# A change to a kernel

A Trainium2 kernel in raw Bass. Each change is traced through the code before it is run; then its result is given, and at the end why.

## The inputs

From the reference program:

~~~python
kernel_name = 'mk_gps_d2_gnn_r8_21a7ee'
~~~

The reference program's inputs, by name, type and shape:

~~~text
x: float32 [1250, 512]
src: int32 [20000]
dst: int32 [20000]
edge_attr_8: float32 [20000, 8]
L0_gnn_ln_g: float32 [512]
L0_gnn_ln_b: float32 [512]
L0_gnn_Wq: float32 [512, 512]
L0_gnn_bq: float32 [512]
L0_gnn_Wk: float32 [512, 512]
L0_gnn_bk: float32 [512]
L0_gnn_Wv: float32 [512, 512]
L0_gnn_bv: float32 [512]
L0_gnn_W1: float32 [512, 512]
L0_gnn_b1: float32 [512]
L0_gnn_W2: float32 [512, 512]
L0_gnn_b2: float32 [512]
L0_mix_Wqkv: float32 [1536, 512]
L0_mix_Wout: float32 [512, 512]
L0_mix_bout: float32 [512]
L0_ffn_Wg: float32 [512, 8]
L0_ffn_bg: float32 [8]
L0_ffn_W1: float32 [8, 512, 256]
L0_ffn_b1: float32 [8, 256]
L0_ffn_W2: float32 [8, 256, 512]
L0_ffn_b2: float32 [8, 512]
L1_gnn_W1l: float32 [512, 512]
L1_gnn_b1l: float32 [512]
L1_gnn_W1r: float32 [512, 512]
L1_gnn_W2l: float32 [512, 512]
L1_gnn_b2l: float32 [512]
L1_gnn_W2r: float32 [512, 512]
L1_gnn_ln1_w: float32 [512]
L1_gnn_ln1_b: float32 [512]
L1_gnn_ln2_w: float32 [512]
L1_gnn_ln2_b: float32 [512]
L1_mix_Wq: float32 [512, 512]
L1_mix_Wk: float32 [512, 512]
L1_mix_Wv: float32 [512, 512]
L1_mix_Wo: float32 [512, 512]
L1_mix_bo: float32 [512]
L1_mix_proj: float32 [266, 64]
L1_ffn_Wg: float32 [512, 16]
L1_ffn_bg: float32 [16]
L1_ffn_We: float32 [16, 512, 512]
L1_ffn_be: float32 [16, 512]
~~~

## The kernel

This version passes the check below. Parts that the changes do not touch are left out, as marked.

~~~python
from collections import namedtuple
from contextlib import ExitStack
import concourse.bass as bass
from concourse import mybir
import numpy as np
P = 128
N = 1250
D = 512
E = 20000
H = 8
HD = D // H
NT = 10
NP = NT * P
# ... lines 14 to 16 left out
CH = [(0, 512), (512, 512), (1024, 256)]
EP = 125
ET = E // EP
ST = 176
TILES = 166
BITS = 24
# ... lines 23 to 62 left out
    return c, np.broadcast_to(np.arange(NP, dtype=np.float16), (P, NP)).copy()
class Build:
# ... lines 65 to 67 left out
    def over(self, name, new, shape, dt=F32, words=0):
        return self.nc.alloc_sbuf_tensor_at(f"s{self.stage}_{new}", shape, dt, offset=self.where[name] + 4 * words)
    def tools(self, ctx, sems):
        nc = self.nc
        self.stage = n = self.stage + 1
        def sb(name, shape, dt=F32):
            self.where[name] = -(-nc.sbuf_base // 32) * 32
            return ctx.enter_context(nc.sbuf_tensor(f"s{n}_{name}", shape, dt))
        ps = lambda name, shape, dt=F32: ctx.enter_context(nc.psum_tensor(f"s{n}_{name}", shape, dt))
        self.held = held = []
        ctx.callback(self.clear, held)
        s = namedtuple("Semaphores", sems)(*[self.semaphore(f"{n}_{self.stage}") for n in sems.split()])
        return sb, ps, s
# ... lines 81 to 87 left out
def chain(eng, sem):
    n = [0]
    def link(ins):
        n[0] += 1
        ins.then_inc(sem, 1)
        eng.wait_ge(sem, n[0])
    return link
class Filler:
# ... lines 96 to 103 left out
    def done(self, ins):
        ins.then_inc(self.full, 1)
class Emptier:
# ... lines 107 to 112 left out
    def done(self, ins):
        ins.then_inc(self.free, 1)
    def all_done(self):
        self.eng.wait_ge(self.free, self.n)
def product(nc, dst, lhs, rhs, first=True, last=True):
    for i, (x, y) in enumerate(zip(lhs, rhs)):
        ins = nc.tensor.matmul(dst, x, y, start=first and i == 0, stop=last and i == len(lhs) - 1)
# ... lines 120 to 124 left out
def chunks(w, c0=0, cw=D):
# ... lines 126 to 181 left out
def prepare(b, top):
    nc, a = b.nc, b.a
    psb, _, _ = b.tools(top, "")
    b.cst = psb("cst", [P, 1056 + BITS])
    b.iota_h = psb("iota_h", [P, NP], F16)
# ... lines 187 to 198 left out
    cst = b.cst
# ... lines 200 to 208 left out
    with ExitStack() as ctx:
        sb, ps, s = b.tools(ctx, "cst_in iota_in x_in ids_in ew_in gb_in zeroed stats roots root2 scaled xn tp tp_free onehot "
                                "chain_v counted offs_ps based pairs mm mm_free ids rec_ready pad_ready zero_in "
                                "pad_out kv_sb consts lnb")
        w_in = [b.semaphore(f"w_in{i}") for i in range(2)]
# ... lines 214 to 233 left out
        before = sb("before", [EP, EP], BF16)
# ... lines 235 to 240 left out
        bank = [ps(f"bank{i}", [P, D]) for i in range(8)]
# ... lines 242 to 252 left out
        def _(sp):
            sp.dma_start(ids_i[:, 0, :], a["src"].rearrange("(p t) -> p t", p=EP)).then_inc(s.ids_in, 16)
            sp.dma_start(cst[:, :], a["c_cst"]).then_inc(s.cst_in, 16)
            sp.dma_start(ids_i[:, 1, :], a["dst"].rearrange("(p t) -> p t", p=EP)).then_inc(s.ids_in, 16)
            sp.dma_start(b.R0[:, 0:NT - 1, :], a["x"][0:FULL].rearrange("(t p) d -> p t d", p=P)).then_inc(s.x_in, 16)
            sp.wait_ge(s.zeroed, 1)
# ... lines 259 to 267 left out
            sp.dma_start(b.iota_h[:, :], a["c_iota"]).then_inc(s.iota_in, 16)
# ... lines 269 to 298 left out
        def _(act):
# ... lines 300 to 304 left out
            for k in range(HISTS):
                src = take()
                nc.scalar.activation(hist[:, :, 32 * k:32 * k + 32], src[:HI, :].rearrange("p (t l) -> p l t", t=32),
                                     ACT.Copy).then_inc(s.tp_free, 1)
            act.wait_ge(s.stats, 1)
            nc.scalar.activation(ln[:, 0, :], ln[:, 0, :], ACT.Sqrt).then_inc(s.roots, 1)
            for g in range(TURNS):
                src = take()
                nc.scalar.activation(ohT[:, 8 * g:8 * g + 8, 0:EP],
                                     src[:, :].bitcast(BF16)[:HI + LO, :].rearrange("p (t e) -> p t e", t=8)[:, :, 0:EP],
                                     ACT.Copy).then_inc(s.tp_free, 1)
# ... lines 316 to 323 left out
            for t0, nt in GRP:
                for c in range(KC):
# ... lines 326 to 328 left out
                    nc.scalar.activation(b.xnT[:, c, cols], src[:, 0:nt * P], ACT.Copy).then_inc(s.tp_free, 1)
        @block.vector
        def _(dve):
            link = chain(dve, s.chain_v)
            v = nc.vector
            v.memset(b.R0[96:P, NT - 1, :], 0.0).then_inc(s.zeroed, 1)
# ... lines 335 to 339 left out
            for part in range(4):
# ... lines 341 to 343 left out
                v.tensor_tensor(oh[:EP, t, HI:], hilo[:, 1, t].unsqueeze(2).broadcast_to([EP, QT, LO]),
                                cst[:EP, 256 + HI:256 + HI + LO].unsqueeze(1).broadcast_to([EP, QT, LO]),
                                ALU.is_equal).then_inc(s.onehot, 1)
# ... lines 347 to 379 left out
            v.tensor_tensor(base[1], by_tile, base[0], ALU.subtract).then_inc(s.based, 1)
# ... lines 381 to 387 left out
            def place(g):
                t0 = 12 * g
                nt = sum(k for _, k in GROUPS[g])
                for t, k in GROUPS[g]:
# ... lines 392 to 397 left out
                    v.tensor_tensor(pick[:, 0:k, EP:WB].rearrange("p t (i l) -> p t i l", i=2),
                                    src[:, :, EP:WB].rearrange("p t (i l) -> p t i l", i=2),
                                    oh[:EP, t:t + k, HI:].unsqueeze(2).broadcast_to([EP, k, 2, LO]), ALU.mult).then_inc(s.mm_free, 1)
# ... lines 401 to 431 left out
            v.tensor_copy(lnb[:, :, :], b.cols[:, KC:2 * KC].unsqueeze(2).broadcast_to([P, KC, P])).then_inc(s.lnb, 1)
# ... lines 433 to 442 left out
        def _(pe):
# ... lines 444 to 463 left out
            for g in range(TURNS):
# ... lines 465 to 469 left out
                if g == 7:
                    pe.wait_ge(s.counted, 1)
                    nc.tensor.matmul(totals[:HI, 256:257], cst[:HI, 352:352 + HI], off[:, 0:1], start=True, stop=True)
                    nc.tensor.matmul(totals[:HI, 257:258], cst[:HI, 432:432 + HI], off[:, 0:1], start=True, stop=True).then_inc(s.offs_ps, 1)
                if g == 8:
                    pe.wait_ge(s.pairs, 1)
                    nc.tensor.matmul(totals[:HI, 258:259], cst[:HI, 512:512 + HI], off[:, 3:4], start=True, stop=True)
                    nc.tensor.matmul(totals[0:1, 264:275], off[:, 3:4], cst[:HI, 592:603], start=True, stop=True).then_inc(s.offs_ps, 1)
# ... lines 478 to 508 left out
def linear_attention(b, top):
    nc, a, cst = b.nc, b.a, b.cst
    ident = cst[:, 0:128]
    with ExitStack() as ctx:
        sb, ps, s = b.tools(ctx, "fa fa_free fd fd_free kmax kexp qsub qexp qn v_in krow qT_in ctx_in cv ca "
                                "dst_oh dst_ps dst_sb deg_out deg_in degmax q_in")
        w_in = [b.semaphore(f"mw_in{i}") for i in range(3)]
# ... lines 516 to 535 left out
        WORDS = TILES // BITS + 1
        begin = sb("begin", [1, NT - 1])
        step = b.over("q", "step", [1, WORDS * BITS, NT - 1])
# ... lines 539 to 541 left out
        bank = [ps(f"bank{i}", [P, D]) for i in range(8)]
# ... lines 543 to 567 left out
        def _(pe):
# ... lines 569 to 628 left out
            for m in range(KC):
                pe.wait_ge(s.ctx_in, m + 1)
                for c0, cw in CH:
                    dst = fill_a()
                    nc.tensor.matmul(dst[:, 0:cw], cx[:, m, :], qT[:, m, c0:c0 + cw], start=True, stop=True).then_inc(s.fa, 1)
# ... lines 634 to 636 left out
        def _(act):
            n = [0]
            def empty(out, shape, sem):
# ... lines 640 to 644 left out
                nc.scalar.activation(out, src, ACT.Copy).then_inc(s.fa_free, 1)
# ... lines 646 to 674 left out
        def _(dve):
# ... lines 676 to 688 left out
            nc.vector.tensor_tensor(oh_lo[:EP, :, :], hilo[:, 1, :].unsqueeze(2).broadcast_to([EP, ET, LB]),
                                    cst[:EP, 128:128 + LB].unsqueeze(1).broadcast_to([EP, ET, LB]),
                                    ALU.is_equal).then_inc(s.dst_oh, 1)
# ... lines 692 to 704 left out
            for t in range(NT):
                dve.wait_ge(s.fd, t + 1)
                link(nc.vector.tensor_reduce(hm[:, t, 0, :], heads(bank[4 + t % 4][:, :]), AX.X, ALU.max))
                nc.vector.tensor_tensor(heads(q[:, t, :]), heads(bank[4 + t % 4][:, :]), each(hm[:, t, 0, :]),
                                        ALU.subtract).then_inc(s.qsub, 1)
# ... lines 710 to 716 left out
            for m in range(KC):
                dve.wait_ge(s.fd, NT + m + 1)
                nc.vector.scalar_tensor_tensor(out=cx[:, m, :], in0=bank[4 + (NT + m) % 4][:, 0:P], scalar=rsum[:, m:m + 1],
                                               in1=cst[:, 656:784], op0=ALU.mult, op1=ALU.mult).then_inc(s.ctx_in, 1)
# ... lines 721 to 728 left out
def groups_of(b, pe):
    at = pe.alloc_register()
# ... lines 731 to 734 left out
        yield t, pe.snap(at, min_val=0, max_val=NT - 1)
    pe.free_register(at)
def edge_scores(b, top):
    nc, a = b.nc, b.a
    psb, _, _ = b.tools(top, "")
    b.AT = psb("AT", [P, NT, NP], F32R)
    b.AT_dram = nc.dram_tensor("AT_dram", (P, NT, NP), F32).ap()
    b.vals = psb("vals", [P, NT, D])
    b.den = psb("den", [P, NT, 3 * H])
# ... lines 744 to 749 left out
    b.recs = psb("recs", [P, ST, RW])
    b.W = psb("W", [P, ST, H])
# ... lines 752 to 754 left out
    with ExitStack() as ctx:
        QUADS = -(-TILES // 4)
        sb, ps, s = b.tools(ctx, "loaded loaded1 identb ids idsT dist away ohT qe prod red wv_in vs vs_free v_sb")
# ... lines 758 to 770 left out
        V_FROM, V_EVERY = 12, 3
# ... lines 772 to 774 left out
        recs, W, cst = b.recs, b.W, b.cst
# ... lines 776 to 778 left out
        def _(sp):
            by_lane = b.rec_dram.rearrange("(p t) w -> p t w", p=P)
            sp.dma_start(recs[:, 0:KB, :], by_lane[:, 0:KB, :]).then_inc(s.loaded, 16)
            sp.dma_start(recs[:, KB:ST, :], by_lane[:, KB:ST, :]).then_inc(s.loaded1, 16)
# ... lines 783 to 805 left out
        def _(act):
            def one_hots(v):
                w = P * len(quad(v))
                act.wait_ge(s.dist, v + 1)
                nc.scalar.activation(away[v % 2][:, 0:w], psD[v % 2][:, 0:w], ACT.Square, bias=cst[:, 603:604], scale=-1.0).then_inc(s.away, 1)
# ... lines 811 to 813 left out
                nc.scalar.activation(ohT[v % 2][:, 0:w], away[v % 2][:, 0:w], ACT.Relu, bias=cst[:, 129:130], scale=-1.0).then_inc(s.ohT, 1)
            act.wait_ge(s.ids, 1)
            nc.scalar.activation(idsT[:, :], psD[1][0:QUADS, :], ACT.Copy).then_inc(s.idsT, 1)
# ... lines 817 to 819 left out
        def _(dve):
            nc.vector.tensor_copy(b.identb[:, :], cst[:, 0:128]).then_inc(s.identb, 1)
# ... lines 822 to 840 left out
            for t in range(TILES):
                k, rest = divmod(t - V_FROM - V_EVERY * KC, V_EVERY * KC)
# ... lines 843 to 852 left out
            dve.wait_ge(s.red, TILES)
        @block.tensor
        def _(pe):
# ... lines 856 to 870 left out
            for v in range(QUADS):
# ... lines 872 to 874 left out
                for i in quad(v):
# ... lines 876 to 882 left out
                    if (t - V_FROM) % V_EVERY == 0 and 0 <= k <= NT:
# ... lines 884 to 888 left out
                        ins = nc.tensor.matmul(psV[k % 2][:, :], lhs, wv[:, c, :], start=(c == 0), stop=(c == KC - 1))
                        if c == KC - 1:
                            ins.then_inc(s.vs, 1)
def edge_softmax(b, top):
    nc, cst = b.nc, b.cst
    G = ST // 16
    VB = 8
    b.ring = top.enter_context(ExitStack())
    psb, _, _ = b.tools(b.ring, "")
    b.vbuf = [psb(f"vbuf{i}", [P, D]) for i in range(VB)]
    b.v_arrived = [b.semaphore(f"v_in{i}") for i in range(VB)]
    with ExitStack() as ctx:
        sb, ps, s = b.tools(ctx, "c srep_s tpw tps evac ends sel selc carried squared minus back spread tb fin less fw fw_free row1")
# ... lines 902 to 907 left out
        M = [b.over("AT", f"M{q}", [P, G, P], F32, q * G * P) for q in range(2)]
        X = sb("X", [P, 4, G])
        Y = sb("Y", [H, 4, ST])
        nf = sb("nf", [H, ST])
        cf = sb("cf", [H, ST + 2])
        mc = sb("mc", [H, 2, ST])
        UV = sb("UV", [H, 2, ST + 2])
# ... lines 915 to 917 left out
        bank = [ps(f"sb{i}", [P, D]) for i in range(8)]
        W, recs = b.W, b.recs
        ident = cst[:, 0:128]
        flat = lambda x: x[:, :, :].rearrange("p g e -> p (g e)")
        by_group = lambda g0, g1: W[:, :, :].rearrange("p (t g) h -> p t (g h)", t=16)[:, :, g0 * H:g1 * H]
        third = lambda n: (4 * n, min(4 * n + 4, G))
        block = ctx.enter_context(nc.Block())
        @block.sync
        def _(sp):
            sp.wait_ge(s.back, 1)
            sp.dma_start(LRb[:, :, :].rearrange("p q g -> p (q g)"), LR[:, :, :, :].rearrange("h t q g -> h t (q g)")).then_inc(s.spread, 16)
        @block.vector
        def _(dve):
            link = chain(dve, s.c)
            v = nc.vector
            v.tensor_copy(srep[:, :, :, :], recs[:, 0:ST, 3].rearrange("p (t g) -> p g t", t=16).unsqueeze(2).broadcast_to([P, G, H, 16])).then_inc(s.srep_s, 1)
            v.scalar_tensor_tensor(out=Wg[:, :, :, :].rearrange("p g h t -> p t (g h)"), in0=W[:, :, :].rearrange("p (t g) h -> p t (g h)", t=16),
                                   scalar=SCALE, in1=recs[:, 0:ST, 4:RW],
# ... lines 936 to 939 left out
            v.memset(UV[:, 1, ST:ST + 1], -BIG)
            v.memset(cf[:, 0:1], -BIG)
            link(v.memset(cf[:, ST:ST + 1], -BIG))
# ... lines 943 to 954 left out
            link(v.tensor_tensor(mc[:, 0, 1:ST], Y[:, 2, 1:ST], Y[:, 3, 0:ST - 1], ALU.not_equal))
            link(v.tensor_scalar(cf[:, 1:ST], mc[:, 0, 1:ST], -BIG, None, ALU.mult))
            v.scalar_tensor_tensor(out=mc[:, 0, :], in0=nf[:, :], scalar=-BIG, in1=cf[:, 0:ST], op0=ALU.mult, op1=ALU.add)
            v.scalar_tensor_tensor(out=mc[:, 1, :], in0=nf[:, :], scalar=-BIG, in1=cf[:, 1:ST + 1], op0=ALU.mult, op1=ALU.add)
# ... lines 959 to 961 left out
            v.tensor_tensor_scan(UV[:, 0, 1:ST + 1], mc[:, 0, :], Y[:, 1, :], -BIG, ALU.add, ALU.max)
            link(v.tensor_tensor_scan(UV[:, 1, 0:ST][:, ::-1], mc[:, 1, ::-1], Y[:, 0, ::-1], -BIG, ALU.add, ALU.max))
            by_tile = lambda x: x.rearrange("h (t g) -> h t g", t=16)
            v.tensor_tensor(LR[:, :, 0, :], by_tile(UV[:, 0, 0:ST]), by_tile(cf[:, 0:ST]), ALU.add)
            link(v.tensor_tensor(LR[:, :, 1, :], by_tile(UV[:, 1, 1:ST + 1]), by_tile(cf[:, 1:ST + 1]), ALU.add))
            v.engine_nop().then_inc(s.back, 1)
            dve.wait_ge(s.minus, 2)
            dve.wait_ge(s.spread, 16)
# ... lines 970 to 977 left out
            def subtract(n):
                g0, g1 = third(n)
                dve.wait_ge(s.fin, n + 1)
                v.tensor_tensor(by_group(g0, g1), Wg[:, g0:g1, :, :].rearrange("p g h t -> p t (g h)"),
                                bank[3 + n][:, 0:(g1 - g0) * P].rearrange("p (x t) -> p t x", t=16), ALU.subtract).then_inc(s.less, 1)
            carry(0)
            carry(1)
            subtract(0)
            carry(2)
            subtract(1)
            subtract(2)
        @block.gpsimd
        def _(pool):
            nc.gpsimd.tensor_copy(b1[:, :, :], b.cols[:, 8:8 + KC].unsqueeze(2).broadcast_to([P, KC, P])).then_inc(s.row1, 1)
            for t in range(VB):
# ... lines 993 to 1029 left out
        @block.scalar
        def _(act):
            for which, dst in ((0, flat(Ft)), (1, Wt)):
                for n in range(3):
                    w = (min(4 * n + 4, G) - 4 * n) * P
                    act.wait_ge(s.tps, 3 * which + n + 1)
                    nc.scalar.activation(dst[:, 4 * n * P:4 * n * P + w], bank[3 * which + n][:, 0:w], ACT.Copy).then_inc(s.evac, 1)
            fw = Emptier(act, bank[6:8], s.fw, s.fw_free)
            def folded(out):
                src = fw.take()
                fw.done(nc.scalar.activation(out, src[:, :], ACT.Copy))
            act.wait_ge(s.evac, 3)
            act.wait_ge(s.selc, 1)
            nc.scalar.activation(Y[:, 2:4, :].rearrange("h q (t g) -> h q t g", t=16),
                                 bank[1][:H, 0:16 * 2 * G].rearrange("h (t q g) -> h q t g", t=16, q=2), ACT.Copy).then_inc(s.carried, 1)
            for q, e in ((0, 0), (1, P - 1)):
                for g in range(G):
                    last = nc.scalar.activation(M[q][:, g, :], Ft[:, g, :], ACT.Square, bias=Ft[:, g, e:e + 1], scale=-1.0)
                last.then_inc(s.squared, 1)
                act.wait_ge(s.squared, q + 1)
                nc.scalar.activation(M[q][:, :, :], M[q][:, :, :], ACT.Copy, scale=-BIG).then_inc(s.minus, 1)
                folded(b.w12[:, q, :])
            folded(b.w12[:, 2, :])
            for n in range(3):
                g0, g1 = third(n)
                act.wait_ge(s.less, n + 1)
                nc.scalar.activation(by_group(g0, g1), by_group(g0, g1), ACT.Exp).then_inc(s.tpw, 1)
            folded(b.w12[:, 3, :])
            folded(b.b12[:, :])
            act.wait_ge(s.tpw, 3)
def gather_values(b, t):
    k = t % len(b.vbuf)
    b.nc.gpsimd.indirect_dma_start(out=b.vbuf[k][:, :], out_offset=None, in_=b.v_dram,
                                   in_offset=bass.IndirectOffsetOnAxis(ap=b.recs[:, t, 2:3].bitcast(I32), axis=0)
                                   ).then_inc(b.v_arrived[k], 16)
def weigh(nc, b, t):
    by_head = b.vals[:, t, :].rearrange("p (h d) -> p h d", h=H)
    return nc.vector.tensor_tensor(by_head, by_head, b.den[:, t, 0:H].unsqueeze(2).broadcast_to([P, H, HD]), ALU.mult)
# ... lines 1068 to 1074 stand in the diff
        sb("parts", [P, 3 * KC * D])
        b.where_parts = b.where["parts"]
        part_of = lambda i, n, dt: b.over("parts", n, [P, KC, D], dt, i * KC * D)
        w12h, woh, wo, wol = part_of(0, "w12h", F32R), part_of(1, "woh", F32R), part_of(2, "wo", F32), part_of(2, "wol", F32R)
        w12l = b.over("w12", "w12l", [P, KC, D], F32R)
# ... lines 1080 to 1093 stand in the diff
        def _(sp):
# ... lines 1095 to 1101 stand in the diff
            for t in range(VB, TILES):
                pool.wait_ge(made[t % 2], (t - VB) // 2 + 1)
                gather_values(b, t)
        @block.vector
# ... lines 1106 to 1133 stand in the diff
            nc.vector.tensor_tensor(wol[:, :, :], wo[:, :, :], woh[:, :, :], ALU.subtract)
            rden = b.den[:, :, 0:H]
            dve.wait_ge(s.kept, 2 * NT)
            link(nc.vector.tensor_tensor(rden, rden, b.den[:, :, H:2 * H], ALU.add))
            link(nc.vector.scalar_tensor_tensor(out=rden, in0=rden, scalar=1e-16, in1=b.den[:, :, 2 * H:3 * H], op0=ALU.add, op1=ALU.add))
            link(nc.vector.reciprocal(rden, rden))
            for t in range(2):
                link(weigh(nc, b, t))
        @block.tensor
        def _(pe):
            for t, g in groups_of(b, pe):
                i, u = t % 2, t // 2
# ... lines 1146 to 1155 stand in the diff
        def _(act):
            def clear(j):
                for k, w in enumerate(WIDE):
                    last = nc.scalar.activation(acc[:, j % 2, k, 0:w], zeros[:, 0:w], ACT.Copy)
                last.then_inc(s.ready, 1)
            act.wait_ge(s.zeroed, 1)
            clear(0)
            clear(1)
            for j in range(NT):
                if j == 1:
                    nc.scalar.activation(w12h[:, :, :], b.w12[:, :, :], ACT.Copy).then_inc(s.w12h, 1)
                    act.wait_ge(s.wo_in, 16)
                    nc.scalar.activation(woh[:, :, :], wo[:, :, :], ACT.Copy).then_inc(s.woh, 1)
                if j < NT - 1:
                    end = act.value_load(b.starts[0:1, j + 1:j + 2], min_val=1, max_val=TILES)
                    act.wait_ge(s.used, end)
# ... lines 1172 to 1190 stand in the diff
    b.mid.close()
def expert_in(sp, b, e):
    sp.dma_start(b.wall[:, e, 0:2 * D].rearrange("p (c n) -> p c n", c=KC), row_chunks(b.a["L0_ffn_W1"][e])).then_inc(b.wall_in, 16)
    sp.dma_start(b.wall[:, e, 2 * D:4 * D].rearrange("p (c n) -> p c n", c=2), row_chunks(b.a["L0_ffn_W2"][e])).then_inc(b.wall_in, 16)
def expert_of(eng, words, regs, k):
    eng.reg_mov(regs[k % 3], (words[k // 7] >> (3 * (k % 7))) & (EXP0 - 1))
    return eng.snap(regs[k % 3], min_val=0, max_val=EXP0 - 1)
def block_in(nc, b, k, out, x_in):
    nc.gpsimd.indirect_dma_start(out=out, out_offset=None, in_=b.x_rows,
                                 in_offset=bass.IndirectOffsetOnAxis(ap=b.rows[:, k:k + 1], axis=0)).then_inc(x_in[k % 4], 16)
def attention_out(b, top):
    nc, a, cst = b.nc, b.a, b.cst
    ident = cst[:, 0:128]
    b.route = top.enter_context(ExitStack())
    psb, _, _ = b.tools(b.route, "")
    b.wall = psb("wall", [P, EXP0, 4 * D])
    b.rows = b.over("den", "rows", [P, BLOCKS], I32, 128)
    b.experts = b.over("den", "experts", [P, 4], I32, 160)
    b.b1 = psb("b1", [P, EXP0, HID0])
    b.x_rows = nc.dram_tensor("x_rows", (NP, D), F32).ap()
    b.wall_in = b.semaphore("wall_in")
    with ExitStack() as ctx:
        sb, ps, s = b.tools(ctx, "fa fa_free fd fd_free fv fv_half fv_free lg lg_free pf pf_free b_in listed routed g_in normed biased stats sd scaled xf cv cp "
                                "consts expd shifted sums hot inv rows stored kept wo_used mixh mixl vTl")
        EARLY = 4
        assert b.where["wall"] + 4 * EARLY * 4 * D == b.where_parts
        w12h, w12l, woh, wol = b.w12h, b.w12l, b.woh, b.wol
        vTh, vTl = ([b.over("wall", f"{n}{i}", [P, KC, P], F32R, 7 * 4 * D + (2 * k + i) * D) for i in range(2)] for k, n in enumerate(("vTh", "vTl")))
        sb("gap", [P, 112])
        sb("wr_in", [P, 3 * D])
        b.wl = b.over("w12", "wl", [P, KC, D])
        wr_in = b.over("wr_in", "wr_rest", [P, 3, D])
        b.wr = [b.over("b12", "wr_first", [P, D])[:, :]] + [wr_in[:, i, :] for i in range(3)]
        bias, bout = b.over("wr_in", "bias", [P, 1, D]), b.over("b1", "bout", [P, D])
        mixh, mixl = b.over("wr_in", "mixh", [P, KC, P], F32R, D), b.over("xnT", "mixl", [P, KC, NP], F32R)
        wg, bg = sb("wg", [P, KC, EXP0]), sb("bg", [P, EXP0])
        place, both = sb("place", [P, EXP0]), sb("both", [P, NT, EXP0], BF16)
        lgs, top8, chosen = b.over("wr_in", "lgs", [P, NT, EXP0], F32, 2 * D + 80), sb("top8", [P, NT, 8]), sb("chosen", [P, 2])
# ... lines 1229 to 1236 left out
        b.pos, b.best = b.over("den", "pos", [P, NT, 2], I32), b.over("den", "best", [P, NT, 2], F32, 24)
        b.comb = b.over("den", "comb", [P, NT, EXP0], F32, 48)
# ... lines 1239 to 1248 left out
        bank = [ps(f"bank{i}", [P, D]) for i in range(8)]
        _, _, z = b.tools(ctx, "xt xts hid hb gel ht hts sec ysb wl_in")
        XB, YB = 4, 3
        x_in = [b.semaphore(f"x_in{i}") for i in range(XB)]
        y_out = [b.semaphore(f"y_out{i}") for i in range(YB)]
        over = lambda name, shape, words: b.over("xnT", name, shape, F32, words)
# ... lines 1255 to 1264 left out
        each = lambda x, nt: x.unsqueeze(2).broadcast_to([P, nt, EXP0])
        col = lambda x, nt: x.broadcast_to([P, nt, EXP0])
        block = ctx.enter_context(nc.Block())
        @block.sync
        def _(sp):
# ... lines 1270 to 1276 left out
            sp.dma_start(b.b1[:, :, :].rearrange("p e n -> p (e n)"), a["L0_ffn_b1"].rearrange("e n -> (e n)").unsqueeze(0).broadcast_to([P, EXP0 * HID0])
                         ).then_inc(b.wall_in, 16)
            for t in range(NT):
# ... lines 1280 to 1284 left out
                sp.dma_start(b.x_rows[t * P:(t + 1) * P, :], vals[:, t, :]).then_inc(s.kept if t < 6 else s.stored, 16)
# ... lines 1286 to 1297 left out
        def _(pool):
            link = chain(pool, s.cp)
            def mixed(t):
# ... lines 1301 to 1305 left out
                nc.gpsimd.tensor_tensor(mixl[:, :, t * P:(t + 1) * P], x, mixh[:, :, :], ALU.subtract).then_inc(s.mixl, 1)
# ... lines 1307 to 1316 left out
            pool.wait_ge(s.kept, 16 * 6)
            pool.wait_ge(s.stored, 16 * (NT - 6))
# ... lines 1319 to 1325 left out
        def _(dve):
            link = chain(dve, s.cv)
            v = nc.vector
            pidx, iota, e8 = cst[:, 603:604], cst[:, 128:256], cst[:, 784:792]
# ... lines 1330 to 1336 left out
            def low(t):
# ... lines 1338 to 1340 left out
                turned_v.done(v.tensor_tensor(vTl[t % 2][:, :, :], src[:, :].rearrange("p (c n) -> p c n", c=KC), vTh[t % 2][:, :, :],
                                              ALU.subtract))
# ... lines 1343 to 1376 left out
            def places(t0, t1):
                n, m = slice(2 * t0, 2 * t1), 2 * (t1 - t0)
                if t0 == 0:
                    dve.wait_ge(s.kept, 16 * 6)
# ... lines 1381 to 1432 left out
            v.tensor_tensor(in_block[:, :, :], wide(hi[:, 1, :], 2 * NT, NB), iota[:, 0:NB].unsqueeze(1).broadcast_to([P, 2 * NT, NB]),
                            ALU.is_equal).then_inc(s.hot, 1)
# ... lines 1435 to 1449 left out
            v.tensor_tensor(lgs[:, :, :], lgs[:, :, :], top8[:, :, 0:1].broadcast_to([P, NT, EXP0]), ALU.subtract).then_inc(s.shifted, 1)
# ... lines 1451 to 1481 left out
        def _(act):
# ... lines 1483 to 1504 left out
            def turned_x(k):
# ... lines 1506 to 1508 left out
                nc.scalar.activation(xT[k % 2][:, :, :], xTb[k % 2][:, :].rearrange("p (c n) -> p c n", c=KC), ACT.Copy).then_inc(z.xts, 1)
# ... lines 1510 to 1514 left out
            def turned_h(k):
# ... lines 1516 to 1518 left out
                nc.scalar.activation(hT[k % 2][:, :, :], hTb[k % 2][:, 0:HID0].rearrange("p (c n) -> p c n", c=2), ACT.Copy).then_inc(z.hts, 1)
# ... lines 1520 to 1529 left out
        def _(pe):
# ... lines 1531 to 1543 left out
            def counts(t):
# ... lines 1545 to 1553 left out
            for t in range(NT + 2):
# ... lines 1555 to 1560 left out
                if t < NT:
# ... lines 1562 to 1564 left out
                    product(nc, dst[:, :], xh + xl + xh, chunks(woh) * 2 + chunks(wol), last=False).then_inc(s.wo_used, 1)
# ... lines 1566 to 1636 left out
def sage(b, top):
    nc, a, cst = b.nc, b.a, b.cst
    ident = cst[:, 0:128]
    with ExitStack() as ctx:
        sb, ps, s = b.tools(ctx, "fa fa_free fy fy_half fy_free fd fd_free stats sd scaled xn z_in hn hw hb h1 cv  "
# ... lines 1642 to 1653 left out
        xT_in = [b.semaphore(f"xT_in{i}") for i in range(len(CH))]
# ... lines 1655 to 1657 left out
        bank = [ps(f"bank{i}", [P, D]) for i in range(8)]
        R0, xn, xnT, AT = b.R0, b.vals, b.xnT, b.AT
        GB = 4
        g_in = [b.semaphore(f"g_in{i}") for i in range(GB)]
# ... lines 1662 to 1681 left out
        A32 = b.over("AT", "A32", [P, NT, NP])
# ... lines 1683 to 1685 left out
        def _(sp):
# ... lines 1687 to 1689 left out
            with sp.If(few == 0):
                sp.dma_start(A32[:, :, :], b.AT_dram).then_inc(s.at_in, 16)
            for i in range(2):
# ... lines 1693 to 1700 left out
                else:
                    sp.wait_ge(s.acc, 4)
# ... lines 1703 to 1711 left out
            for i, (c0, cw) in enumerate(CH):
                sp.dma_start(xnT[:, :, c0:c0 + cw], xT_dram[:, :, c0:c0 + cw]).then_inc(xT_in[i], 16)
# ... lines 1714 to 1716 left out
        def _(pe):
# ... lines 1718 to 1784 left out
            for t in range(NT):
                pe.wait_ge(s.xl, min(t // 4, len(CH) - 1) + 1)
# ... lines 1787 to 1789 left out
        def _(act):
# ... lines 1791 to 1795 left out
            def h_in(t):
# ... lines 1797 to 1799 left out
                nc.scalar.activation(xf[:, :, :], src[:, :].rearrange("p (c n) -> p c n", c=KC), ACT.Copy).then_inc(s.xf, 1)
# ... lines 1801 to 1809 left out
            nc.scalar.activation(b2_hi[:, :], b2[:, :], ACT.Copy).then_inc(s.b_hi, 1)
            for n, (t0, nt) in enumerate(GRP):
                act.wait_ge(s.cbt, n + 1)
                nc.scalar.activation(combT[:, t0 * P:(t0 + nt) * P], bank[6 + n % 2][:E3, 0:nt * P], ACT.Copy).then_inc(s.cbs, 1)
# ... lines 1814 to 1820 left out
            for layer, rows in ((0, h), (1, xn)):
# ... lines 1822 to 1828 left out
                for t in range(NT + 1):
# ... lines 1830 to 1840 left out
                    if layer and t in (2, 3):
                        act.wait_ge(s.wv_in, 16)
                        for c in range(2 * t - 4, 2 * t - 2):
                            nc.scalar.activation(wvh[:, c, :], wv[:, c, :], ACT.Copy).then_inc(s.wvh, 1)
                    if layer and 4 <= t < 4 + len(CH):
                        act.wait_ge(xT_in[t - 4], 16)
                        c0, cw = CH[t - 4]
                        nc.scalar.activation(xh[:, :, c0:c0 + cw], xnT[:, :, c0:c0 + cw], ACT.Copy).then_inc(s.xh, 1)
            fv = Emptier(act, bank[6:8], s.fv, s.fv_free)
            for t in range(NT):
# ... lines 1851 to 1854 left out
                if t in (1, 2):
                    for c in range(2 * t - 2, 2 * t):
                        nc.scalar.activation(wkh[:, c, :], wk[:, c, :], ACT.Copy).then_inc(s.wkh, 1)
        @block.vector
        def _(dve):
# ... lines 1860 to 1865 left out
            v.tensor_tensor(comb3[:, :, EXP0:2 * EXP0], b.comb[:, :, :], comb3[:, :, 0:EXP0], ALU.subtract).then_inc(s.c24, 1)
# ... lines 1867 to 1873 left out
            def h_low(t):
# ... lines 1875 to 1877 left out
                v.tensor_tensor(xlo[t % 2][:, :, :], xf[:, :, :], xhi[t % 2][:, :, :], ALU.subtract).then_inc(s.xlo, 1)
# ... lines 1879 to 1887 left out
            def expert_sums(t):
                for k in range(2):
                    n = 2 * t + k
                    dve.wait_ge(g_in[n % GB], 16 * (n // GB + 1))
                    if k:
                        dve.wait_ge(s.acc, n)
                    v.scalar_tensor_tensor(out=R0[:, t, :], in0=yg[n % GB], scalar=b.best[:, t, k:k + 1], in1=R0[:, t, :],
                                           op0=ALU.mult, op1=ALU.add).then_inc(s.acc, 1)
                dve.wait_ge(s.acc, 2 * t + 2)
# ... lines 1897 to 1906 left out
            for layer, out in ((0, h), (1, xn)):
# ... lines 1908 to 1914 left out
                for t in range(NT + 3):
# ... lines 1916 to 1923 left out
                    if layer and 5 <= t < 5 + len(CH):
                        c0, cw = CH[t - 5]
                        dve.wait_ge(s.xh, t - 4)
                        v.tensor_tensor(xl[:, :, c0:c0 + cw], xnT[:, :, c0:c0 + cw], xh[:, :, c0:c0 + cw], ALU.subtract).then_inc(s.xl, 1)
                    if layer and t in (3, 4):
                        for c in range(2 * t - 6, 2 * t - 4):
                            dve.wait_ge(s.wvh, c + 1)
                            v.tensor_tensor(wvl[:, c, :], wv[:, c, :], wvh[:, c, :], ALU.subtract).then_inc(s.wvl, 1)
# ... lines 1932 to 1943 left out
            for c in range(KC):
                dve.wait_ge(s.wkh, c + 1)
                v.tensor_tensor(wkl[:, c, :], wk[:, c, :], wkh[:, c, :], ALU.subtract).then_inc(s.wkl, 1)
        @block.gpsimd
        def _(pool):
            for n in range(2 * NT):
                if n >= GB:
                    pool.wait_ge(s.acc, n - GB + 1)
# ... lines 1952 to 1954 left out
            def w_low(c):
                pool.wait_ge(s.whi, c + 1)
                if c < KC:
                    nc.gpsimd.tensor_tensor(wll[:, c, :], wl[:, c, :], wlh[:, c, :], ALU.subtract).then_inc(s.wll, 1)
                else:
                    nc.gpsimd.tensor_tensor(wrl[c - KC], wr[c - KC], wrh[:, c - KC, :], ALU.subtract).then_inc(s.wrl, 1)
# ... lines 1961 to 1981 left out
def performer(b, top):
    nc, a, cst = b.nc, b.a, b.cst
# ... lines 1984 to 1987 left out
    with ExitStack() as ctx:
        sb, ps, s = b.tools(ctx, "w_in whs wls wos p_in p_zero ones_in bo biased cv "
# ... lines 1990 to 2016 left out
        kmax, kb, qmax, qb, den, rd = (sb(n, [P, NT, H]) for n in ("kmax", "kb", "qmax", "qb", "den", "rd"))
# ... lines 2018 to 2041 left out
        bank = [banks[:, i, :] for i in range(8)]
        sums = bank[6][:, 64:64 + 2 * KC].rearrange("p (c t) -> p c t", c=KC)
        acc = b.over("E0", "acc", [P, D], F32, KC * D)
# ... lines 2045 to 2051 left out
        def _(sp):
            W = ("L1_mix_Wq", "L1_mix_Wo")
            sp.wait_ge(s.p_zero, 1)
            for i in range(2):
                sp.dma_start(pj[i * HD:(i + 1) * HD, i, :], a["L1_mix_projT"]).then_inc(s.p_in, 16)
# ... lines 2057 to 2059 left out
            sp.wait_ge(s.used, NT)
            for i in range(2):
                if i:
                    sp.wait_ge(s.wls, i)
                sp.dma_start(wst[:, :, :], row_chunks(a[W[i]])).then_inc(s.w_in, 16)
# ... lines 2065 to 2068 left out
            for c in range(KC):
                sp.dma_start(wes[:, c, :], w[:, bass.ds(e, 1), c, :]).then_inc(we_in[c], 16)
            sp.dma_start(be[:, :], a["L1_ffn_be"][bass.ds(e, 1), :].broadcast_to([P, D])).then_inc(s.be_in, 16)
# ... lines 2072 to 2076 left out
        def _(pool):
            g = nc.gpsimd
            g.memset(pj[:, :, :], 0.0).then_inc(s.p_zero, 1)
            def split(i):
                pool.wait_ge(s.w_in, 16 * (i + 1))
                g.tensor_copy(WH[i + 1][:, :, :], wst[:, :, :]).then_inc(s.whs, 1)
                pool.wait_ge(s.whs, i + 1)
                g.tensor_tensor(WL[i + 1][:, :, :], wst[:, :, :], WH[i + 1][:, :, :], ALU.subtract).then_inc(s.wls, 1)
# ... lines 2085 to 2095 left out
            pool.wait_ge(s.used, NT)
# ... lines 2097 to 2108 left out
            g.tensor_tensor(acc[:, :], xf[:, 0, :], xf[:, 1, :], ALU.add).then_inc(s.added, 1)
            for t in range(2, NT - 1):
                pool.wait_ge(s.xf, t + 1)
                pool.wait_ge(s.added, t - 1)
                g.tensor_tensor(acc[:, :], acc[:, :], xf[:, t, :], ALU.add).then_inc(s.added, 1)
# ... lines 2114 to 2120 left out
        def _(pe):
# ... lines 2122 to 2164 left out
            for n in range(2 * NT):
# ... lines 2166 to 2170 left out
                last.then_inc(s.used, 1)
# ... lines 2172 to 2200 left out
            for k in range(len(GH) + 3):
                dashes(k, (0, 1, 2))
                if k >= 3:
# ... lines 2204 to 2211 left out
                    last.then_inc(s.used, 1)
# ... lines 2213 to 2266 left out
        def _(act):
            f = nc.scalar.activation
            fs = Emptier(act, bank[0:4], s.fs, s.fs_free)
            def transposed(nsq):
                for k in range(KC * len(CH)):
# ... lines 2272 to 2275 left out
                    f(sq[k % 2][:, 0:cw], src[:, 0:cw], ACT.Square, scale=NORM).then_inc(s.sqs, 1)
# ... lines 2277 to 2280 left out
            for n in range(NT * H // 2):
                t, p = divmod(n, H // 2)
                if not by_dve(n):
                    act.wait_ge(s.km, n + 1)
                    f(dash[NT * (p // 2) + t][:valid(t), 2 * (p % 2):2 * (p % 2) + 2, :], twin[n % 3][:valid(t)], ACT.Copy).then_inc(s.km_act, 1)
            def contexts(r):
                act.wait_ge(s.used, (r + 1) * NT)
                for h in range(4):
                    f(cT[:VW, 4 * r + h, :], bank[4 * r + h][:VW, 0:M], ACT.Copy).then_inc(s.ctx_in, 1)
# ... lines 2290 to 2308 left out
            for k in range(len(GH) + 3):
# ... lines 2310 to 2317 left out
                if k >= 3:
                    t0, nt, h = GH[k - 3]
                    if h % 2:
                        act.wait_ge(s.used, 2 * NT + k - 2)
                        f(xh[:, h // 2, t0 * P:(t0 + nt) * P], bank[6 + ((k - 3) // 2) % 2][:, 0:nt * P], ACT.Copy).then_inc(s.oq_half, 1)
                if 2 <= k < len(GH) + 2:
                    t0, nt, h = GH[k - 2]
                    if k >= 4:
                        act.wait_ge(s.used, 2 * NT + k - 3)
# ... lines 2327 to 2493 left out
~~~

## The check

Each version is built for the chip and then run in the instruction-level simulator with its race detector on. The run must end, and the outputs must be finite and agree with the reference within bounds. A version can fail by a data race, a semaphore race, a deadlock, NaN or inf, wrong values, a read of memory that it has not written, or a refusal by the build. The simulator fills memory that was never written with NaN and refuses most reads of bytes that still belong to an earlier tile.

## Change 1, to the kernel above

~~~diff
--- before.py
+++ after.py
@@ -1068,7 +1068,7 @@
 def edge_sums(b, top):
     nc = b.nc
     with ExitStack() as ctx:
-        sb, ps, s = b.tools(ctx, "zeroed made0 made1 oh0 oh1 used ready kept counts rounded stored split cv wo_in w12h woh")
+        sb, ps, s = b.tools(ctx, "zeroed made0 made1 oh0 oh1 used ready kept counts rounded stored split spread cv wo_in w12h woh")
         vbuf, arrived, VB = b.vbuf, b.v_arrived, len(b.vbuf)
         made, oh_s = (s.made0, s.made1), (s.oh0, s.oh1)
         zeros = sb("zeros", [P, D])
@@ -1080,14 +1080,19 @@
         b.w12h, b.w12l, b.woh, b.wol = w12h, w12l, woh, wol
         ohf = [sb(f"ohf{i}", [P, P]) for i in range(2)]
         ohb = [ohf[i][:, :].bitcast(BF16)[:, 1::2] for i in range(2)]
-        ohd = [sb(f"ohd{i}", [P, NP], BF16) for i in range(2)]
+        RING, DW = 4, NP + 32
+        ohd = sb("ohd", [P, RING, DW], BF16)
         vw = [sb(f"vw{i}", [P, D]) for i in range(2)]
         PART = ST // 8
         W3 = [sb(f"W3_{i}", [P, PART, 3 * H], BF16) for i in range(2)]
         rest = sb("rest", [P, PART, H])
-        A32 = [sb(f"A32_{i}", [P, NP]) for i in range(2)]
+        A32 = sb("A32_0", [P, NP]), b.over("AT", "A32_1", [P, NP], F32, (NT - 1) * NP)
+        home = lambda j: A32[j % 2 if j < NT - 1 else 0]
         acc = ps("acc", [P, 2, 4, D])
         WIDE = (512, 512, 256 + 3 * H, D)
+        SPAN = ST // 16
+        w_ps = [acc[:, 0, 2, 288 + i * SPAN * H:288 + (i + 1) * SPAN * H].rearrange("p (t h) -> p t h", h=H) for i in range(2)]
+        iota_ps = acc[:, 1, 2, 288:288 + P]
         recs, W = b.recs, b.W
         block = ctx.enter_context(nc.Block())
         @block.sync
@@ -1095,7 +1100,7 @@
             sp.dma_start(wo[:, :, :], row_chunks(b.a["L0_mix_WoutT"])).then_inc(s.wo_in, 16)
             for j in range(NT):
                 sp.wait_ge(s.counts, 3 * (j + 1))
-                sp.dma_start(b.AT_dram[:, j, :], A32[j % 2][:, :]).then_inc(s.stored, 16)
+                sp.dma_start(b.AT_dram[:, j, :], home(j)[:, :]).then_inc(s.stored, 16)
                 sp.wait_ge(s.stored, 16 * (j + 1))
         @block.gpsimd
         def _(pool):
@@ -1106,28 +1111,44 @@
         def _(dve):
             link = chain(dve, s.cv)
             nc.vector.memset(zeros[:, :], 0.0).then_inc(s.zeroed, 1)
-            def split(k):
+            def split(k, step):
                 w, w3 = W[:, k * PART:(k + 1) * PART, :], W3[k % 2]
-                if k >= 2:
-                    dve.wait_ge(s.used, (k - 1) * PART)
-                link(nc.vector.tensor_copy(w3[:, :, 0:H], w))
-                link(nc.vector.tensor_tensor(rest[:, :, :], w, w3[:, :, 0:H], ALU.subtract))
-                link(nc.vector.tensor_copy(w3[:, :, H:2 * H], rest[:, :, :]))
-                nc.vector.tensor_tensor(w3[:, :, 2 * H:3 * H], rest[:, :, :], w3[:, :, H:2 * H],
-                                        ALU.subtract).then_inc(s.split, 1)
-                dve.wait_ge(s.split, k + 1)
+                if step:
+                    dve.wait_ge(s.split, 4 * k + step)
+                if step == 0:
+                    ins = nc.vector.tensor_copy(w3[:, :, 0:H], w)
+                elif step == 1:
+                    ins = nc.vector.tensor_tensor(rest[:, :, :], w, w3[:, :, 0:H], ALU.subtract)
+                elif step == 2:
+                    ins = nc.vector.tensor_copy(w3[:, :, H:2 * H], rest[:, :, :])
+                else:
+                    ins = nc.vector.tensor_tensor(w3[:, :, 2 * H:3 * H], rest[:, :, :], w3[:, :, H:2 * H], ALU.subtract)
+                ins.then_inc(s.split, 1)
+            def spread(n):
+                nc.vector.tensor_copy(w_ps[n % 2], W[:, n * SPAN:(n + 1) * SPAN, :]).then_inc(s.spread, 1)
+            link(nc.vector.tensor_copy(iota_ps, b.cst[:, 128:256]))
+            spread(0)
+            for step in range(4):
+                split(0, step)
             for t in range(TILES):
                 i, u = t % 2, t // 2
-                if t % PART == 0:
-                    split(t // PART)
+                k, at = divmod(t, PART)
+                if (k + 1) * PART < TILES and at % 4 == 3 and at < 16:
+                    split(k + 1, at // 4)
+                if t % SPAN == 6 and (t // SPAN + 1) * SPAN < TILES:
+                    spread(t // SPAN + 1)
                 if t >= 2:
                     dve.wait_ge(s.used, t - 1)
-                nc.vector.tensor_scalar(ohd[i][:, :], b.iota_h[:, :], recs[:, t, 1:2], None, ALU.is_equal)
-                nc.vector.tensor_scalar(ohf[i][:, :], b.cst[:, 128:256], recs[:, t, 0:1], None, ALU.is_equal).then_inc(oh_s[i], 1)
+                if i == 0:
+                    dve.wait_ge(s.split, 4 * (k + 1))
+                    nc.vector.tensor_copy(ohd[:, t % RING:t % RING + 2, NP:NP + 3 * H], W3[k % 2][:, at:at + 2, :])
+                nc.vector.tensor_scalar(ohd[:, t % RING, 0:NP], b.iota_h[:, :], recs[:, t, 1:2], None, ALU.is_equal)
+                nc.vector.tensor_scalar(ohf[i][:, :], iota_ps, recs[:, t, 0:1], None, ALU.is_equal).then_inc(oh_s[i], 1)
                 dve.wait_ge(arrived[t % VB], 16 * (t // VB + 1))
+                dve.wait_ge(s.spread, t // SPAN + 1)
                 nc.vector.tensor_tensor(vw[i][:, :].rearrange("p (h d) -> p h d", h=H),
-                                        vbuf[t % VB][:, :].rearrange("p (h d) -> p h d", h=H),
-                                        W[:, t, :].unsqueeze(2).broadcast_to([P, H, HD]), ALU.mult).then_inc(made[i], 1)
+                                        w_ps[t // SPAN % 2][:, t % SPAN, :].unsqueeze(2).broadcast_to([P, H, HD]),
+                                        vbuf[t % VB][:, :].rearrange("p (h d) -> p h d", h=H), ALU.mult).then_inc(made[i], 1)
             dve.wait_ge(s.w12h, 1)
             nc.vector.tensor_tensor(w12l[:, :, :], b.w12[:, :, :], w12h[:, :, :], ALU.subtract)
             dve.wait_ge(s.woh, 1)
@@ -1146,10 +1167,8 @@
                 into = lambda k, w: acc[:, bass.ds(g & 1, 1), k, 0:w].rearrange("p s w -> p (s w)") if t else acc[:, 0, k, 0:w]
                 pe.wait_ge(s.ready, g + 1)
                 pe.wait_ge(oh_s[i], u + 1)
-                for k, (c0, cw) in enumerate(CH):
-                    nc.tensor.matmul(into(k, cw), ohb[i], ohd[i][:, c0:c0 + cw], start=False, stop=False, skip_group_check=True)
-                den = acc[:, bass.ds(g & 1, 1), 2, 256:256 + 3 * H].rearrange("p s w -> p (s w)") if t else acc[:, 0, 2, 256:256 + 3 * H]
-                nc.tensor.matmul(den, ohb[i], W3[t // PART % 2][:, t % PART, :], start=False, stop=False, skip_group_check=True)
+                for k, c0, cw in ((2, 1024, 256 + 3 * H), (0, 0, 512), (1, 512, 512)):
+                    nc.tensor.matmul(into(k, cw), ohb[i], ohd[:, t % RING, c0:c0 + cw], start=False, stop=False, skip_group_check=True)
                 pe.wait_ge(made[i], u + 1)
                 nc.tensor.matmul(into(3, D), ohf[i][:, :], vw[i][:, :], start=False, stop=False, skip_group_check=True).then_inc(s.used, 1)
         @block.scalar
@@ -1172,19 +1191,19 @@
                 else:
                     act.wait_ge(s.used, TILES)
                 if j >= 2:
-                    act.wait_ge(s.stored, 16 * (j - 1))
-                    act.wait_ge(s.rounded, j - 1)
+                    act.wait_ge(s.stored, 16 * (j - 1 if j < NT - 1 else j))
+                    act.wait_ge(s.rounded, j - 1 if j < NT - 1 else j)
                 pV, pA = acc[:, j % 2, 3, :], acc[:, j % 2, :, :]
                 for out, src in ((b.vals[:, j, :], pV), (b.den[:, j, :], pA[:, 2, 256:256 + 3 * H])):
                     nc.scalar.activation(out, src, ACT.Copy).then_inc(s.kept, 1)
                 for k, (c0, cw) in enumerate(CH):
-                    nc.scalar.activation(A32[j % 2][:, c0:c0 + cw], pA[:, k, 0:cw], ACT.Copy).then_inc(s.counts, 1)
+                    nc.scalar.activation(home(j)[:, c0:c0 + cw], pA[:, k, 0:cw], ACT.Copy).then_inc(s.counts, 1)
                 if j + 2 < NT:
                     act.wait_ge(s.kept, 2 * (j + 1))
                     act.wait_ge(s.counts, 3 * (j + 1))
                     clear(j + 2)
                 act.wait_ge(s.counts, 3 * (j + 1))
-                nc.scalar.activation(b.AT[:, j, :], A32[j % 2][:, :], ACT.Copy).then_inc(s.rounded, 1)
+                nc.scalar.activation(b.AT[:, j, :], home(j)[:, :], ACT.Copy).then_inc(s.rounded, 1)
             act.wait_ge(s.kept, 2 * NT)
             act.wait_ge(s.rounded, NT)
     b.ring.close()
~~~

### Trace

1. Hunks in order.
- The semaphore list gains `spread`.
- `ohd` becomes one ring [P, 4, 1312] BF16.
- The second A32 moves over AT row 9, and `home(j)` selects between the two.
- `w_ps` takes two [P, 11, 8] areas in `acc[:, 0, 2, 288:464]`, and `iota_ps` takes `acc[:, 1, 2, 288:416]`.
- The sync store uses `home(j)`.
- DVE: `split` is cut into steps, `spread` is added, and the one-hot and `vw` operands change.
- PE: four matmuls plus one become three plus one, with k=2 issued first.
- ACT: waits at j = 9 are raised, and `home` is used.

2. Constants. TILES = 166, ST = 176, PART = 22, SPAN = 11, 3H = 24. `w_ps` spans 288 to 288+176 = 464 of 512, and `iota_ps` spans 288 to 416. The accumulators use 0 to 280 (`WIDE[2]` = 256+24). There is no byte overlap. `acc` is [P, 2, 4, 512] fp32, eight banks: `w_ps` is in bank 2 and `iota_ps` in bank 6, the same banks that `into(2, 280)` writes for slots 0 and 1.

3. Space: `ohd` goes from 2·2560 = 5120 B to 4·2624 = 10496 B, and removing one A32 saves 5120 B. The net growth is 256 B per partition. The total cannot be formed from the printed lines. `parts` is allocated before `ohd`, so the later `where_parts` assertion is not moved by this.

4. `split` counts. Block 0 gives 4 increments up front. During block k, at = 3, 7, 11, 15 run steps 0 to 3 of block k+1, while (k+1)·22 < 166, so through block 7. Step s of block k waits for 4k+s, which is exactly the number issued before it. At even t, `dve.wait_ge(s.split, 4 * (k + 1))` is met: t = 0 needs 4, t = 22 needs 8 (issued by t = 15), t = 154 needs 32. No hang arises.

5. Is W3 overwritten while read? The old wait on `s.used` protected the PE's read of W3. The PE now reads only `ohd`, so W3's sole reader is the DVE copy. Block k+1's step 0 runs at at = 3, after the last reader of block k−1, at t = 22k−2. Through the intervening `s.used` waits that reader's tile has passed the PE. `rest` is rewritten at step 1, behind waits that cover the earlier step 3. Both close.

6. Ring. At even t the copy fills columns 1280:1304 of slots t%4 and t%4+1. For t = 4 these are slots 0 and 1, last read by tiles 0 and 1; `dve.wait_ge(s.used, t - 1)` is 3, so tiles 0 to 2 are complete. At t = 164, at = 10, the copy takes W3 rows 10:12 into slots 0 and 1. Tile 165 uses slot 1. The PE reads 1024:1304, all written; 1304:1312 is never read. `oh_s` is raised by the later DVE instruction, as it was for the old `ohd`.

7. `spread` counts. `spread(0)` is up front, then n = t//11+1 at t = 6, 17, ..., up to n = 15 (165 < 166), giving 16 increments. Tile 165 waits for 165//11+1 = 16. The slice for n = 15 is W[165:176], inside ST. The area n%2 was last read by tile 11(n−1)−1, seven tiles before the rewrite; the `s.used` wait chain through `made` covers that read. The byte order is sound.

8. A32 over AT. Odd j through 7 use AT row 9; j = 8 and j = 9 use A32_0. At j = 8 the waits are stored ≥ 112 and rounded ≥ 7, which cover j = 6. At j = 9 they are stored ≥ 144 and rounded ≥ 9, covering j = 8's use of A32_0 and j = 7's use of row 9 before `b.AT[:, 9, :]` is written. Rows 0 to 8 written earlier do not touch row 9. This closes.

9. Operand rules. `vw` has one PSUM input and one SBUF input, and `ohf` has one PSUM input with a pointer scalar. DVE writes to PSUM are fp32. The PE outputs are 280 and 512 columns, each in one bank. All matmuls use `start=False`, so no matmul in this loop clears bits; ACT seeds zero, which is safe either way. These are legal.

10. Question: are the two engines kept apart per bank? The Trainium skill's PSUM page says that two different engines accessing one bank and quadrant at the same time collide even at disjoint columns, with nothing arbitrating. Tile 0: DVE issues `ohf` with `.then_inc(oh_s[i], 1)`. The PE wakes on `pe.wait_ge(oh_s[i], u + 1)` (`ready` is 1 after `clear(0)`) and first issues k = 2, a 280-column write into bank 2, partitions 0 to 127. DVE meanwhile waits for `arrived` and `spread`, neither of which involves this matmul, and reads `w_ps` in bank 2. The only later meeting point is `made`, which the PE takes after all three one-hot matmuls. So nothing orders DVE's read of bank 2 against the PE's write of bank 2.

11. Does some other wait separate them? For tile t the DVE's `used` wait covers tiles up to t−2 only. Tile t−1's matmuls and t's one-hot matmuls remain unordered with DVE's read of `w_ps`. With values already prefetched into `vbuf`, the read follows `ohf` closely, right where the k = 2 matmul runs. For odd g, the same holds between the PE's bank 6 write and the `iota_ps` read of the next tile.

12. ACT as well: after `zeroed`, `clear(0)` and `clear(1)` write banks 2 and 6 while DVE runs `tensor_copy(iota_ps, ...)` and `spread(0)` there, with no wait between. Later, ACT evacuates bank 2 of a finished slot 0 while DVE goes on reading `w_ps` for slot 1's tiles. Before the change DVE touched no `acc` bank in the printed loop, and ACT and the PE alternated slots through `ready` and `used`.

13. Weighing: counts, ring reuse, the A32 overlay and operand rules all hold, and bytes never overlap. The unordered sharing of banks 2 and 6 among DVE, PE and ACT is repeated at every tile and starts in the prologue. The forecast is a PSUM bank conflict; the doubt is whether the detector judges by bank or only by bytes, in which case the version would be expected to pass.

Verdict before the run: it fails with a data race (chance of passing: 42 in 100).

### Result

The version failed with a data race.

~~~text
PsumBankConflict: PSUM bank conflict (core 0): Activation WRITE(s11_acc) and the earlier DVE WRITE(s11_acc) both use PSUM bank 6, partitions 0-31, and nothing orders them: the earlier instruction is DVE instruction #819 and engine Activation is only synchronized with DVE instructions through #818.
Prior Instruction I-8559 : DVE TensorCopy out=[dt.float32@s11_acc_set+3360:[[4096, 128], [1, 128]]] in=[dt.float32@s1_cst_set+128:[[1080, 128], [1, 128]]]  update:S[cv_11]++1
Current Instruction I-16750 : ACT Activation out=[dt.float32@s11_acc_set+3072:[[4096, 128], [1, 280]]] in=[dt.float32@s11_zeros_set:[[512, 128], [1, 280]], 0, 1, 0] func=ActivationFunctionType.Copy 
~~~

## Trying a fix

Step 12 found this: `clear(1)` writes bank 6 (Activation, offset 3072, 280 columns) unordered after DVE #819, the `iota_ps` copy at offset 3360. `w_ps` repeats it in bank 2. `acc` fills all eight banks, so both operands must stay in SBUF, with `spread` gone.

~~~diff
--- before.py
+++ after.py
@@ -1069,5 +1069,5 @@
     nc = b.nc
     with ExitStack() as ctx:
-        sb, ps, s = b.tools(ctx, "zeroed made0 made1 oh0 oh1 used ready kept counts rounded stored split spread cv wo_in w12h woh")
+        sb, ps, s = b.tools(ctx, "zeroed made0 made1 oh0 oh1 used ready kept counts rounded stored split cv wo_in w12h woh")
         vbuf, arrived, VB = b.vbuf, b.v_arrived, len(b.vbuf)
         made, oh_s = (s.made0, s.made1), (s.oh0, s.oh1)
@@ -1091,7 +1091,4 @@
         acc = ps("acc", [P, 2, 4, D])
         WIDE = (512, 512, 256 + 3 * H, D)
-        SPAN = ST // 16
-        w_ps = [acc[:, 0, 2, 288 + i * SPAN * H:288 + (i + 1) * SPAN * H].rearrange("p (t h) -> p t h", h=H) for i in range(2)]
-        iota_ps = acc[:, 1, 2, 288:288 + P]
         recs, W = b.recs, b.W
         block = ctx.enter_context(nc.Block())
@@ -1125,8 +1122,4 @@
                     ins = nc.vector.tensor_tensor(w3[:, :, 2 * H:3 * H], rest[:, :, :], w3[:, :, H:2 * H], ALU.subtract)
                 ins.then_inc(s.split, 1)
-            def spread(n):
-                nc.vector.tensor_copy(w_ps[n % 2], W[:, n * SPAN:(n + 1) * SPAN, :]).then_inc(s.spread, 1)
-            link(nc.vector.tensor_copy(iota_ps, b.cst[:, 128:256]))
-            spread(0)
             for step in range(4):
                 split(0, step)
@@ -1136,6 +1129,4 @@
                 if (k + 1) * PART < TILES and at % 4 == 3 and at < 16:
                     split(k + 1, at // 4)
-                if t % SPAN == 6 and (t // SPAN + 1) * SPAN < TILES:
-                    spread(t // SPAN + 1)
                 if t >= 2:
                     dve.wait_ge(s.used, t - 1)
@@ -1144,9 +1135,8 @@
                     nc.vector.tensor_copy(ohd[:, t % RING:t % RING + 2, NP:NP + 3 * H], W3[k % 2][:, at:at + 2, :])
                 nc.vector.tensor_scalar(ohd[:, t % RING, 0:NP], b.iota_h[:, :], recs[:, t, 1:2], None, ALU.is_equal)
-                nc.vector.tensor_scalar(ohf[i][:, :], iota_ps, recs[:, t, 0:1], None, ALU.is_equal).then_inc(oh_s[i], 1)
+                nc.vector.tensor_scalar(ohf[i][:, :], b.cst[:, 128:256], recs[:, t, 0:1], None, ALU.is_equal).then_inc(oh_s[i], 1)
                 dve.wait_ge(arrived[t % VB], 16 * (t // VB + 1))
-                dve.wait_ge(s.spread, t // SPAN + 1)
                 nc.vector.tensor_tensor(vw[i][:, :].rearrange("p (h d) -> p h d", h=H),
-                                        w_ps[t // SPAN % 2][:, t % SPAN, :].unsqueeze(2).broadcast_to([P, H, HD]),
+                                        W[:, t, :].unsqueeze(2).broadcast_to([P, H, HD]),
                                         vbuf[t % VB][:, :].rearrange("p (h d) -> p h d", h=H), ALU.mult).then_inc(made[i], 1)
             dve.wait_ge(s.w12h, 1)
~~~

After the patch DVE touches no bank of `acc` in this stage, so only PE and ACT share those banks, as in the passing version. No memory is added, and every `spread` wait leaves with its increments. The merged denominator columns, the four-slot ring, the stepped `split` and the overlay of AT row 9 stay. Their counts close on the trace, but the first message stopped the run before they were exercised; a hidden fault there is the remaining risk. Chance of passing: 87 in 100.

The patched version passed the check.

The run confirms that the patch cures the fault; it was not run on a chip. The waits in the remaining hunks were checked together, and none of those hunks is proven alone. Given up are the PSUM copies and `spread`. "so both operands must stay in SBUF" is too strong: waits that keep DVE, PE and ACT apart in banks 2 and 6 would be another cure.

## Why change 1 failed

The rule comes from the Trainium skill's PSUM page: accesses by two engines to one bank and 32-partition quadrant have to be ordered. Before the change DVE touched no bank of `acc` in these lines, so `clear(0)` and `clear(1)` needed only `zeroed`.

A chip would be at risk: the page reports error 1004, wrong reads and mostly dropped writes when such accesses overlap. Whether the prologue pair overlaps in time there is not known.

The trace in hindsight. The verdict was right. Steps 10 and 11 give further unordered pairs, DVE against PE, which the failing run did not report; the patched version has none of them.

Step 4 is false in one place: "Step s of block k waits for 4k+s". Step 0 issues no wait, because of `if step:`; steps 1 to 3 wait for 4k+1 to 4k+3. Its conclusion that nothing hangs stands.

Step 5 is false where it calls the DVE copy W3's sole reader and says that the PE reads only `ohd`. Steps 1 and 3 of `split` read W3 too, and the PE also reads `ohf` and `vw`. Its conclusion stands: `dve.wait_ge(s.split, 4 * (k + 1))` covers those reads of a block before its buffer is written again, and the PE no longer reads W3.

The doubt in step 13, "whether the detector judges by bank or only by bytes", is settled: words 3072 to 3351 and 3360 to 3487 are disjoint, and the check still refused them. The ring, the split and the A32 overlay of steps 4 to 6 and 8 remain in the patched version; the `spread` of step 7 does not.

To carry over. When a change puts other data into unused columns of a PSUM bank, check each access to that data against every other engine's access to that bank and quadrant, starting with the initial clears; disjoint columns order nothing.
